# A change to a kernel

A Trainium2 kernel in raw Bass. Each change is traced through the code before it is run; then its result is given, and at the end why.

## The inputs

From the reference program:

~~~python
kernel_name = 'mk_xattn_ffn_d1_seqx_r2_c2380f'
_drawn_inputs = setup_inputs
def setup_inputs(seed: int=0):
    np.random.seed(seed)
    _w = jnp.asarray
    def _rec_inputs():
        import jax
        import jax.numpy as jnp
        _rk = jax.random.key(seed)
        x = -0.0003929 + 0.9999 * jax.random.normal(jax.random.fold_in(_rk, 1), (8, 512, 2048), jnp.float32)
        _lenS = 512 - jax.random.randint(jax.random.fold_in(_rk, 7), (8,), 0, max(1, 512 // 4) + 1, jnp.int32)
        _lenS2 = 512 - jax.random.randint(jax.random.fold_in(_rk, 8), (8,), 0, max(1, 512 // 4) + 1, jnp.int32)
        _ctx_4096P = jax.random.normal(jax.random.fold_in(_rk, 11), (8, 16, 2048), jnp.float32)
        _ctx_4096c = jax.random.dirichlet(jax.random.fold_in(_rk, 511), 0.3 * jnp.ones((16,), jnp.float32), (8, 512))
        _ctx_4096t = jnp.einsum('bsk,bkd->bsd', _ctx_4096c, _ctx_4096P)
        _ctx_4096t = _ctx_4096t * jax.lax.rsqrt(jnp.mean(jnp.square(_ctx_4096t)) + 1e-12) * 0.953939
        ctx_4096 = 2.81802e-05 + 1.00001 * (_ctx_4096t + 0.3 * jax.random.normal(jax.random.fold_in(_rk, 611), (8, 512, 2048), jnp.float32))
        return (x, ctx_4096)
    x, ctx_4096 = _rec_inputs()
    def _L0_xattn_setup():
        import jax, jax.numpy as jnp
        import numpy as np
        EMB_DIM = 256
        HEADS = 8
        key = jax.random.key(seed)
        kq, kk, kv = jax.random.split(key, 3)
        B, C, N = (8, EMB_DIM, 2048)
        q = jax.random.normal(kq, (B, C, N), dtype=jnp.float32)
        k = jax.random.normal(kk, (B, C, N), dtype=jnp.float32)
        v = jax.random.normal(kv, (B, C, N), dtype=jnp.float32)
        return {'q': q, 'k': k, 'v': v}
    _L0_xattn_all = _L0_xattn_setup()
    _L0_xattn_in = {k: v for k, v in _L0_xattn_all.items() if k in ()}
    del _L0_xattn_all
    def _L0_ffn_setup():
        import jax, jax.numpy as jnp
        import numpy as np
        LORA_SCALE = 16.0 / jnp.sqrt(16.0)
        TOP_K = 2
        key = jax.random.key(seed)
        k1, k2, k3, k4 = jax.random.split(key, 4)
        B_, S, D, O, E, R = (4, 1024, 2048, 2048, 4, 16)
        x = jax.random.normal(k1, (B_, S, D), dtype=jnp.float32)
        router_w = jax.random.normal(k2, (E, D), dtype=jnp.float32) * 0.02
        A = jax.random.normal(k3, (E, R, D), dtype=jnp.float32) * 0.02
        B = jax.random.normal(k4, (O,), dtype=jnp.float32)
        B = jax.random.normal(k4, (E, O, R), dtype=jnp.float32) * 0.02
        return {'x': x, 'router_w': router_w, 'A': A, 'B': B}
    _L0_ffn_all = _L0_ffn_setup()
    _L0_ffn_in = {k: v for k, v in _L0_ffn_all.items() if k in ('router_w', 'A', 'B')}
    del _L0_ffn_all
    return {'x': x, 'ctx_4096': ctx_4096, 'L0_ffn_router_w': _L0_ffn_in['router_w'], 'L0_ffn_A': _L0_ffn_in['A'], 'L0_ffn_B': _L0_ffn_in['B']}
def setup_inputs(seed=0):
    import zlib
    import numpy as np
    out = dict(_drawn_inputs(seed))
    spreads = {}
    factors = {}
    for name, (base, spread) in spreads.items():
        noise = np.random.default_rng([zlib.crc32(name.encode()), seed]).standard_normal(out[name].shape)
        drawn = base * np.exp(spread * noise) if base else spread * noise
        out[name] = jnp.asarray(drawn.astype(out[name].dtype))
    for name, factor in factors.items():
        out[name] = (out[name] * factor).astype(out[name].dtype)
    return out
~~~

## The kernel

This version passes the check below. Parts that the changes do not touch are left out, as marked.

~~~python
from contextlib import ExitStack
import concourse.bass as bass
from concourse import mybir
P = 128
ALU = mybir.AluOpType
ACT = mybir.ActivationFunctionType
AX = mybir.AxisListType
F32 = mybir.dt.float32
F32R = mybir.dt.float32r
BF16 = mybir.dt.bfloat16
EPS = 1e-5
LORA_SCALE = 4.0
G = 4
CH = 4
NCH = G * CH
DH = 64
E = 4
R = 16
ER = E * R
NQ = ER + E + 1
COL_SUM = ER + E
COL_SQ = 72
COL_BEATS = 74
COL_RANK = COL_BEATS + 2 * E * E
COL_GREC = COL_RANK + E
COL_GSCALE = COL_GREC + 2
COL_MID = COL_GSCALE + 2
VW = P + 2
C_IDENT = 0
C_ONES = P
C_ORDER = 2 * P
C_HALF = 2 * P + 2 * E * E
C_WIDTH = C_HALF + 2
def after(eng, sem, value):
    if value > 0:
        eng.wait_ge(sem, value)
def xattn_lora_moe_kernel(nc, x, xt, ctxt, wt, bt, consts, out):
    N = x.shape[-1]
    NT = x.shape[0] * x.shape[1] // P
    NP = NT // 2
    W = N // G
    H2 = N // 2
    assert W == CH * P and N == NCH * P and P == 2 * DH and NT % 2 == 0
    x_rows = x.rearrange("b c n -> (b c) n")
    FIRST = -8
    LAST = 4 * (NT - 1) + 29
    with ExitStack() as stack:
        def sb(name, shape, dt=F32):
            return stack.enter_context(nc.sbuf_tensor(name, shape, dt))
        def bank(name, shape=(P, 512)):
            return stack.enter_context(nc.psum_tensor(name, list(shape), F32))
        def sem(name):
            return stack.enter_context(nc.semaphore(name))
        ctx_sb = sb("ctx_sb", [P, 4, NCH // 2, VW, 2])
        ek_sb = sb("ek_sb", [P, 2, NCH, P])
        x_sb = sb("x_sb", [P, 4, N])
        y_sb = sb("y_sb", [P, 8, NCH, P])
# ... lines 58 to 62 left out
        max_n = sb("max_n", [P, 2, P])
# ... lines 64 to 94 left out
        b_hi = sb("b_hi", [P, N], F32R)
        b_lo = sb("b_lo", [P, N], F32R)
# ... lines 97 to 100 left out
        b_rows = sq_a[:].rearrange("p h n -> p (h n)")
        kv_ps = [bank("kv_ps0"), bank("kv_ps1")]
        raw_ps = [bank("raw_ps0", (P, 2, 256)), bank("raw_ps1", (P, 2, 256))]
        num_ps = bank("num_ps", (P, 2, 512))
        delta_ps = [bank("delta_ps0"), bank("delta_ps1")]
        max_ps = num_ps[:, 0, 3 * P:4 * P]
        ctx_landed = [sem(f"ctx_landed{i}") for i in range(4)]
        x_landed = [sem(f"x_landed{i}") for i in range(4)]
        y_landed = [sem(f"y_landed{i}") for i in range(8)]
        out_stored = [sem(f"out_stored{i}") for i in range(8)]
        last_stored = sem("last_stored")
# ... lines 112 to 115 left out
        kmaxT_done = sem("kmaxT_done")
        kv_done = sem("kv_done")
        num_done = sem("num_done")
        raw_done = sem("raw_done")
# ... lines 120 to 123 left out
        delta_done = sem("delta_done")
# ... lines 125 to 136 left out
        b_hi_made = sem("b_hi_made")
        max_made = sem("max_made")
        kmax_made = sem("kmax_made")
# ... lines 140 to 146 left out
        attn_made = sem("attn_made")
        out_made = sem("out_made")
        b_lo_made = sem("b_lo_made")
# ... lines 150 to 173 left out
        def tile_at(q, offset):
            t, g = divmod(q - offset, 4)
            return (t, g) if 0 <= t < NT else (None, g)
        def pair_at(q, offset):
            p, r = divmod(q - 4 - offset, 8)
            return p if r == 0 and 0 <= p < NP else None
        def delta_at(q):
            p, i = divmod(q - 21, 8)
            return (p, i) if 0 <= p < NP else (None, i)
        def chunks(g):
            return slice(g * CH, (g + 1) * CH)
        def cols(g):
            return slice(g * W, (g + 1) * W)
        def pair_slots(p):
            return slice(2 * (p % 4), 2 * (p % 4) + 2)
        block = stack.enter_context(nc.Block())
        @block.sync
        def _(sp):
            PIECES = 2
            CP = NCH // 2 // PIECES
            XW = N // PIECES
            YC = NCH // PIECES
# ... lines 196 to 205 left out
            def store(t, k):
                c = slice(k * YC, (k + 1) * YC)
                sp.dma_start(out[t, :, c, :].rearrange("p j c -> p (j c)"),
                             y_sb[:, t % 8, c, :].rearrange("p j c -> p (j c)")).then_inc(out_stored[t % 8], 16)
            def store_last(i):
                c = slice(2 * i, 2 * i + 2)
                sp.dma_start(out[NT - 2:NT, :, c, :].rearrange("t p j c -> p t (j c)"),
                             y_sb[:, pair_slots(NP - 1), c, :].rearrange("p t j c -> p t (j c)")
                             ).then_inc(last_stored, 16)
# ... lines 215 to 217 left out
            def quarters_done(q, offset):
                return min(q - offset + 1, 4 * NT)
# ... lines 220 to 231 left out
            STEP = 4 // PIECES
            for q in range(0, 4 * NT + 28, STEP):
                last = q + STEP - 1
                p, r = divmod(q - 26, 8)
                if 0 <= p < NP - 1:
                    t, k = 2 * p + r // STEP % 2, r // (2 * STEP)
                    after(sp, raw_done, quarters_done(q - 1, 7))
                    sp.wait_ge(out_made, 8 * p + 8 // PIECES * (k + 1))
                    store(t, k)
                t, r = divmod(q + 10, 4)
                if 3 <= t < NT:
                    after(sp, num_done, 4 * (t - 4) + r + STEP)
                    load_x(t, r // STEP)
                t, r = divmod(q, 4)
                if 2 <= t < NT:
                    after(sp, raw_done, quarters_done(q, 7))
                    if t >= 8:
                        sp.wait_ge(out_stored[t % 8], 16 * PIECES * (t // 8))
                    load_y(t, r // STEP)
                t, r = divmod(q + 16, 4)
                if t < NT:
                    sp.wait_ge(kv_done, 4 * (t - 4) + r + STEP)
                    load_ctx(t, r // STEP)
            for i in range(8):
                sp.wait_ge(out_made, 8 * (NP - 1) + i + 1)
                store_last(i)
            for k in range(8):
                uses = len(range(k, NT - 2, 8))
                sp.wait_ge(out_stored[k], 16 * PIECES * uses)
            sp.wait_ge(last_stored, 16 * 8)
        @block.gpsimd
        def _(pool):
            def shift(t, g):
                if t is None:
                    return
                if g == 0:
                    pool.wait_ge(row_made, t + 1)
                after(pool, kv_done, 4 * (t - 2) + g + 1)
                pool.tensor_tensor(ek_sb[:, t % 2, chunks(g), :].rearrange("p (a b) c -> p a b c", b=2),
                                   ctx_sb[:, t % 4, 2 * g:2 * g + 2, 1:P + 1, :].rearrange("p a c b -> p a b c"),
                                   kmax_row[:, t % 2, :].unsqueeze(1).unsqueeze(1).to_broadcast([P, 2, 2, P]),
                                   ALU.subtract).then_inc(shifted, 1)
            def add_x(t, g):
                if t is None:
                    return
                if g == 0:
                    pool.wait_ge(y_landed[t % 8], 32 * (t // 8 + 1))
                pool.wait_ge(attn_made, 4 * t + g + 1)
                y = y_sb[:, t % 8, chunks(g), :].rearrange("p j c -> p (j c)")
                pool.tensor_tensor(y, attnT[:, g, :], y, ALU.add).then_inc(x1_made, 1)
            def root1(q):
                t, g = tile_at(q, 0)
                if t is None or g:
                    return
                i = t % 4
                pool.wait_ge(var1e_made, t + 1)
                pool.tensor_tensor(rstd1[:, i:i + 1], var1e[:, i:i + 1], minus_half, ALU.pow).then_inc(rstd1_made, 1)
            def root2(q):
                p = pair_at(q, 13)
                if p is None:
                    return
                pool.wait_ge(negmean2_made, p + 1)
                pool.tensor_tensor(mean_sq[:], negmean2[:], negmean2[:], ALU.mult).then_inc(mean_sq_made, 1)
                pool.wait_ge(ex2_made, p + 1)
                pool.wait_ge(mean_sq_made, p + 1)
                pool.tensor_tensor(var2e[:], ex2[:], mean_sq[:], ALU.subtract).then_inc(var2e_made, 1)
                pool.wait_ge(var2e_made, p + 1)
                pool.tensor_tensor(rstd2[:], var2e[:], minus_half.to_broadcast([P, 2]),
                                   ALU.pow).then_inc(rstd2_made, 1)
# ... lines 301 to 304 left out
                pool.memset(kv_sb[h * DH:(h + 1) * DH, :, den:den + 1], 1.0).then_inc(kv_ones_made, 1)
                pool.wait_ge(kv_ones_made, h + 1)
            pool.wait_ge(cst_landed, 16)
            for q in range(FIRST, LAST + 1):
                root1(q)
                shift(*tile_at(q, -3))
                root2(q)
                add_x(*tile_at(q, 5))
        @block.tensor
        def _(pe):
            def turn_max(q):
                t, g = tile_at(q, -4)
                if t is None or g:
                    return
                pe.wait_ge(max_made, 4 * t + 4)
                after(pe, attn_made, 4 * (t - 3) + 3)
                pe.transpose(max_ps, max_n[:, t % 2, :], ident).then_inc(maxT_done, 1)
            def spread_kmax(q):
                t, g = tile_at(q, -3)
                if t is None or g:
                    return
                pe.wait_ge(kmax_made, t + 1)
                after(pe, kv_copied, 2 * t - 2)
                pe.transpose(kv_ps[t % 2][:, P:2 * P], kmax[:, t % 2:t % 2 + 1].to_broadcast([P, P]),
                             ident).then_inc(kmaxT_done, 1)
# ... lines 330 to 345 left out
            def numerator(t, g):
                if t is None:
                    return
                if g == 0:
                    pe.wait_ge(kv_copied, 2 * t + 2)
                    pe.wait_ge(kmax_made, min(t + 3, NT))
                if g % 2 == 0:
                    pe.wait_ge(q_made, 2 * t + g // 2 + 1)
                after(pe, attn_made, 4 * t + g)
                for j in range(CH):
                    c = g * CH + j
                    at = j % 2 * 2 * (DH + 1)
                    mm = pe.matmul(num_ps[:, j // 2, at:at + 2 * (DH + 1)], x_sb[:, t % 4, c * P:(c + 1) * P],
                                   kv_sb[:, t % 2, :], start=True, stop=True, skip_group_check=True)
                mm.then_inc(num_done, 1)
            def project(t, g):
                if t is None:
                    return
                p, odd = divmod(t, 2)
                if g == 0:
                    after(pe, lo_made, p - 1)
                    if t == 0:
                        pe.wait_ge(w_centred, 1)
                pe.wait_ge(x1_made, 4 * t + g + 1)
                for j in range(g * CH, (g + 1) * CH):
                    for half in range(2):
                        c = slice(half * DH, (half + 1) * DH)
                        mm = pe.matmul(raw_ps[p % 2][c, odd, 0:NQ], y_sb[:, t % 8, j, c], w_sb[:, j, :],
                                       start=(odd == 0 and j == 0), stop=(j == NCH - 1), skip_group_check=True)
                mm.then_inc(raw_done, 1)
            def fold_squares(q):
                t, g = tile_at(q, 10)
                if t is None or g:
                    return
                pe.wait_ge(sq_made, 2 * t + 2)
                after(pe, kv_copied, 2 * min(t + 2, NT))
                after(pe, row_made, min(t + 4, NT))
                for k in range(NCH // 4):
                    for s in range(4):
                        sq = sq_b if k >= 2 else sq_a[:, t % 2, :]
                        at = (4 * k + s) % 8 * P
                        mm = pe.matmul(kv_ps[(t + 1) % 2][32 * s:32 * s + 32, 2 * P:3 * P], ones[:, 0:32],
                                       sq[:, at:at + P], start=(k == 0), stop=(k == 3), skip_group_check=True)
                mm.then_inc(sq_folded, 1)
            def sum_squares(q):
                t, g = tile_at(q, 12)
                if t is None or g:
                    return
                p, odd = divmod(t, 2)
                pe.wait_ge(sq_summed, t + 1)
                pe.matmul(raw_ps[p % 2][:, odd, COL_SQ:COL_SQ + 2], sq_sum[:, t % 2, :], ones[:, 0:2],
                          start=False, stop=True, skip_group_check=True).then_inc(sq_done, 1)
            def turn_mid(q):
                p = pair_at(q, 15)
                if p is None:
                    return
                pe.wait_ge(mid_made, 2 * p + 2)
                for d in range(2):
                    pe.transpose(raw_ps[p % 2][:, d, COL_MID:COL_MID + P], mid[:, d, :], ident).then_inc(midT_done, 1)
            def delta(p, i):
                if p is None:
                    return
                if i == 0:
                    pe.wait_ge(lo_made, p + 1)
                    if p == 0:
                        pe.wait_ge(b_hi_made, 1)
                        pe.wait_ge(b_lo_made, 4)
                after(pe, out_made, 8 * p + i - 1)
                for k in range(2):
                    j = 2 * i + k
                    to = delta_ps[i % 2][:, k * 2 * P:(k + 1) * 2 * P]
                    pe.matmul(to, b_hi[:, j * P:(j + 1) * P], midT[:, p % 2, :], start=True, stop=False)
                    mm = pe.matmul(to, b_lo[:, j * P:(j + 1) * P], midT[:, p % 2, :], start=False, stop=True)
                mm.then_inc(delta_done, 1)
# ... lines 420 to 424 left out
            pe.wait_ge(cst_landed, 16)
            for _ in range(40):
                pe.transpose(raw_ps[0][:, 0, 0:P], ident, ident)
            for q in range(FIRST, LAST + 1):
                delta(*delta_at(q))
                turn_max(q)
                sum_squares(q)
                if q == 1:
                    sum_w()
                numerator(*tile_at(q, 5))
                spread_kmax(q)
                kv(*tile_at(q, 0))
                project(*tile_at(q, 7))
                fold_squares(q)
                turn_mid(q)
        @block.scalar
        def _(act):
            def spread_row(t):
                if not 0 <= t < NT:
                    return
                act.wait_ge(kmaxT_done, t + 1)
                after(act, shifted, 4 * (t - 1))
                act.activation(kmax_row[:, t % 2, :], kv_ps[t % 2][:, P:2 * P], ACT.Copy).then_inc(row_made, 1)
# ... lines 448 to 460 left out
            def keys(t, h):
                if not 0 <= t < NT:
                    return
                act.wait_ge(shifted, 4 * t + 2 * h + 2)
                k = ek_sb[:, t % 2, 8 * h:8 * h + 8, :].rearrange("p j c -> p (j c)")
                act.activation(k, k, ACT.Exp).then_inc(ek_made, 1)
            def queries(t, h):
                if not 0 <= t < NT:
                    return
                act.wait_ge(nbias1_made, t + 1)
                half = x_sb[:, t % 4, h * H2:(h + 1) * H2]
                act.activation(half, half, ACT.Exp, bias=nbias1[:, t % 4:t % 4 + 1],
                               scale=rstd1[:, t % 4:t % 4 + 1]).then_inc(q_made, 1)
            def square_x1(t, h):
                if not 0 <= t < NT:
                    return
                act.wait_ge(x1_made, 4 * t + 2 * h + 2)
                after(act, sq_folded, t if h else t - 1)
                if t == 0 and h == 0:
                    act.wait_ge(b_lo_made, 4)
                to = sq_b[:] if h else sq_a[:, t % 2, :]
                act.activation(to, y_sb[:, t % 8, 8 * h:8 * h + 8, :].rearrange("p j c -> p (j c)"),
                               ACT.Square).then_inc(sq_made, 1)
            def copy_kv(t):
                if not 0 <= t < NT:
                    return
                act.wait_ge(rz_made, 2 * t + 2)
                after(act, num_done, 4 * (t - 1))
                if t == 0:
                    act.wait_ge(kv_ones_made, 2)
                for h in range(2):
                    d = slice(h * DH, (h + 1) * DH)
                    act.activation(kv_sb[d, t % 2, h * (DH + 1):h * (DH + 1) + DH], kv_ps[t % 2][d, 1:DH + 1], ACT.Copy,
                                   scale=rz[d, t % 2:t % 2 + 1]).then_inc(kv_copied, 1)
            def copy_squares(t):
                if not 0 <= t < NT:
                    return
                act.wait_ge(sq_folded, t + 1)
                after(act, sq_done, t - 1)
                act.activation(sq_sum[:, t % 2, :], kv_ps[(t + 1) % 2][:, 2 * P:3 * P], ACT.Copy,
                               scale=1.0 / 32.0).then_inc(sq_summed, 1)
            def gate_exp(q):
                p = pair_at(q, 14)
                if p is None:
                    return
                act.wait_ge(rstd2_made, p + 1)
                act.wait_ge(below_made, p + 1)
                for d in range(2):
                    act.activation(gexp[:, d, :], below_max[:, d, :], ACT.Exp,
                                   scale=rstd2[:, d:d + 1]).then_inc(gexp_made, 1)
            def mid_high(q):
                p = pair_at(q, 16)
                if p is None:
                    return
                act.wait_ge(midT_done, 2 * p + 2)
                after(act, delta_done, 8 * (p - 1))
                act.activation(midT[:, p % 2, :].rearrange("p (d c) -> p d c", d=2),
                               raw_ps[p % 2][:, :, COL_MID:COL_MID + P], ACT.Copy).then_inc(hi_made, 1)
            act.wait_ge(cst_landed, 16)
            act.activation(junk[:, 0:P], ident, ACT.Exp).then_inc(tables_loaded, 1)
            act.wait_ge(tables_loaded, 1)
            for q in range(FIRST, LAST + 1):
                T, r = divmod(q, 4)
                if r == 0:
                    mid_high(q)
                    square_x1(T - 2, 0)
                    copy_kv(T - 1)
                    sum_x(T + 1)
                if r == 1:
                    keys(T, 1)
                    spread_row(T + 1)
                    square_x1(T - 2, 1)
                    queries(T - 1, 1)
                if r == 2:
                    gate_exp(q)
                    square_x(T + 1)
                if r == 3:
                    copy_squares(T - 2)
                    keys(T + 1, 0)
                    queries(T, 0)
                if q == 2:
                    act.wait_ge(w_summed, 1)
                    act.activation(w_mean[:], raw_ps[1][:, 0, 0:ER + E], ACT.Copy,
                                   scale=1.0 / N).then_inc(w_mean_made, 1)
                if q == 0:
                    act.wait_ge(b_landed, 16)
                    act.activation(b_hi[:], b_rows, ACT.Copy).then_inc(b_hi_made, 1)
        @block.vector
        def _(dve):
            def max_part(t, g):
                if t is None:
                    return
                if g == 0:
                    dve.wait_ge(ctx_landed[t % 4], 32 * (t // 4 + 1))
                    after(dve, maxT_done, t - 1)
                c = slice(g * 32, (g + 1) * 32)
                dve.tensor_reduce(max_n[:, t % 2, c], ctx_sb[:, t % 4, :, 1 + g * 32:33 + g * 32, :].rearrange("p a c b -> p c a b"), AX.XY,
                                  ALU.max).then_inc(max_made, 1)
            def max_whole(q):
                t, g = tile_at(q, -4)
                if t is None or g:
                    return
                dve.wait_ge(maxT_done, t + 1)
                after(dve, num_done, 4 * (t - 3) + 4)
                after(dve, kmaxT_done, t - 1)
                dve.tensor_reduce(kmax[:, t % 2:t % 2 + 1], max_ps, AX.X, ALU.max).then_inc(kmax_made, 1)
            def bn_part(t, g):
                if t is None or t % 2:
                    return
                if g == 0:
                    dve.wait_ge(x_landed[t % 4], 32 * (t // 4 + 1))
                dve.bn_stats(bn_parts[:, t % 4, g, :], x_sb[:, t % 4, cols(g)]).then_inc(bn_parts_made, 1)
            def ln1_mean(q):
                t, g = tile_at(q, -3)
                if t is None or g or t % 2 == 0:
                    return
                dve.wait_ge(x_summed, t // 2 + 1)
                dve.tensor_scalar(negmean1[:, t % 4:t % 4 + 1], x_sum[:, t % 4:t % 4 + 1], -1.0 / N, None,
                                  ALU.mult).then_inc(negmean1_made, 1)
            def ln1_var(q):
                t, g = tile_at(q, -1)
                if t is None or g:
                    return
                i = t % 4
                if t % 2:
                    dve.wait_ge(x_squared, t // 2 + 1)
                    dve.tensor_scalar(var1e[:, i:i + 1], x_sq[:, i:i + 1], 1.0 / N, EPS, ALU.mult,
                                      ALU.add).then_inc(var1e_made, 1)
                else:
                    dve.wait_ge(bn_parts_made, 2 * t + 4)
                    dve.bn_aggr(bn_out[:, i, :], bn_parts[:, i, :, :].rearrange("p g s -> p (g s)")).then_inc(bn_made, 1)
                    dve.wait_ge(bn_made, t // 2 + 1)
                    dve.tensor_scalar(var1e[:, i:i + 1], bn_out[:, i, 1:2], EPS, None, ALU.add).then_inc(var1e_made, 1)
            def ln1_bias(q):
                t, g = tile_at(q, 1)
                if t is None or g:
                    return
                i = t % 4
                dve.wait_ge(rstd1_made, t + 1)
                if t % 2:
                    dve.tensor_scalar(nbias1[:, i:i + 1], negmean1[:, i:i + 1], rstd1[:, i:i + 1], None,
                                      ALU.mult).then_inc(nbias1_made, 1)
                else:
                    dve.tensor_scalar(nbias1[:, i:i + 1], bn_out[:, i, 0:1], rstd1[:, i:i + 1], -1.0, ALU.mult,
                                      ALU.mult).then_inc(nbias1_made, 1)
            def kv_recip(q):
                t, g = tile_at(q, 4)
                if t is None or g:
                    return
                dve.wait_ge(kv_done, 4 * t + 4)
                after(dve, kv_copied, 2 * t - 2)
                for h in range(2):
                    d = slice(h * DH, (h + 1) * DH)
                    den = h * (DH + 1)
                    dve.reciprocal(rz[d, t % 2:t % 2 + 1], kv_ps[t % 2][d, den:den + 1]).then_inc(rz_made, 1)
            heads = num_ps[:, :, 0:4 * (DH + 1)].rearrange("p b (k w) -> p b k w", w=DH + 1)
            def normalise(t, g):
                if t is None:
                    return
                dve.wait_ge(num_done, 4 * t + g + 1)
                dve.reciprocal(rden[:], heads[:, :, :, DH]).then_inc(rden_made, 1)
                dve.wait_ge(rden_made, 4 * t + g + 1)
                after(dve, x1_made, 4 * (t - 1) + g + 1)
                dve.tensor_tensor(attnT[:, g, :].rearrange("p (b k d) -> p b k d", b=2, d=DH),
                                  heads[:, :, :, 0:DH], rden[:].unsqueeze(3).to_broadcast([P, 2, CH, DH]),
                                  ALU.mult).then_inc(attn_made, 1)
            def add_delta(p, i):
                if p is None:
                    return
                dve.wait_ge(delta_done, 8 * p + i + 1)
                y = y_sb[:, pair_slots(p), 2 * i:2 * i + 2, :]
                dve.tensor_tensor(y, delta_ps[i % 2][:].rearrange("p (j t c) -> p t j c", j=2, t=2), y,
                                  ALU.add).then_inc(out_made, 1)
            def gate_centre(p):
                raw = raw_ps[p % 2]
                dve.wait_ge(raw_done, 8 * p + 8)
                dve.wait_ge(sq_done, 2 * p + 2)
                dve.tensor_scalar(negmean2[:], raw[:, :, COL_SUM], -1.0 / N, None, ALU.mult).then_inc(negmean2_made, 1)
                dve.tensor_scalar(ex2[:], raw[:, :, COL_SQ], 1.0 / N, EPS, ALU.mult, ALU.add).then_inc(ex2_made, 1)
# ... lines 640 to 648 left out
            def centre_weights():
                dve.wait_ge(w_mean_made, 1)
                w = w_sb[:, :, 0:ER + E]
                dve.tensor_tensor(w, w, w_mean[:].unsqueeze(1).to_broadcast([P, NCH, ER + E]),
                                  ALU.subtract).then_inc(w_centred, 1)
            def beats(p):
                return raw_ps[p % 2][:, :, COL_BEATS:COL_BEATS + 2 * E * E].rearrange("p t (i j) -> p t i j", i=E)
            def gate_beats(p, part):
                dve.wait_ge(logits_made, p + 1)
                them = raw_ps[p % 2][:, :, ER:ER + E].unsqueeze(2).to_broadcast([P, 2, E, E])
                it = logits[:].unsqueeze(3).to_broadcast([P, 2, E, E])
                dve.tensor_tensor(beats(p)[:, :, :, part * E:(part + 1) * E], them, it,
                                  ALU.is_ge if part else ALU.is_gt).then_inc(beats_made, 1)
            def gate_mask(p):
                dve.wait_ge(beats_made, 2 * p + 2)
                dve.tensor_tensor(beats_m[:].rearrange("p t i j -> p t (i j)"),
                                  raw_ps[p % 2][:, :, COL_BEATS:COL_BEATS + 2 * E * E],
                                  order_mask.unsqueeze(1).to_broadcast([P, 2, 2 * E * E]),
                                  ALU.mult).then_inc(beats_masked, 1)
            def rank(p):
                return raw_ps[p % 2][:, :, COL_RANK:COL_RANK + E]
            def gate_rank(p):
                dve.wait_ge(beats_masked, p + 1)
                dve.tensor_reduce(rank(p), beats_m[:], AX.X, ALU.add).then_inc(rank_made, 1)
# ... lines 673 to 691 left out
            def gate_mid(p):
                dve.wait_ge(gates_made, p + 1)
                after(dve, midT_done, 2 * p)
                for d in range(2):
                    dve.tensor_tensor(
                        mid[:, d, :].rearrange("p (k e r) -> p k e r", k=2, e=E),
                        raw_ps[p % 2][:, d, 0:ER].rearrange("p (e r) -> p e r", e=E).unsqueeze(1)
                        .to_broadcast([P, 2, E, R]),
                        gates[:, d, :].unsqueeze(1).unsqueeze(3).to_broadcast([P, 2, E, R]),
                        ALU.mult).then_inc(mid_made, 1)
            def mid_low(q):
                p = pair_at(q, 16)
                if p is None:
                    return
                dve.wait_ge(hi_made, p + 1)
                rows = slice(ER, 2 * ER)
                low = midT[rows, p % 2, :].rearrange("p (d c) -> p d c", d=2)
                dve.tensor_tensor(low, raw_ps[p % 2][rows, :, COL_MID:COL_MID + P], low.bitcast(F32),
                                  ALU.subtract).then_inc(lo_made, 1)
            for q in range(FIRST, LAST + 1):
                early = q < 0
                if early:
                    max_whole(q)
                a, b, c = pair_at(q, 13), pair_at(q, 14), pair_at(q, 15)
                if b is not None:
                    gate_beats(b, 0)
                if c is not None:
                    gate_mid(c)
                max_part(*tile_at(q, -8))
                kv_recip(q)
                if a is not None:
                    gate_centre(a)
                if b is not None:
                    gate_beats(b, 1)
                    gate_mask(b)
                mid_low(q)
                bn_part(*tile_at(q, -5))
                add_delta(*delta_at(q))
                if a is not None:
                    gate_logits(a)
                if b is not None:
                    gate_rank(b)
                if not early:
                    max_whole(q)
                normalise(*tile_at(q, 5))
                if a is not None:
                    gate_below(a)
                if b is not None:
                    gate_select(b)
                    gate_sum(b)
                    gate_scale(b)
                ln1_mean(q)
                ln1_var(q)
                ln1_bias(q)
                if q == 4:
                    centre_weights()
                if 0 <= q < 4:
                    if q == 0:
                        dve.wait_ge(b_hi_made, 1)
                    dve.tensor_tensor(b_lo[:, cols(q)], b_rows[:, cols(q)], b_hi[:, cols(q)].bitcast(F32),
                                      ALU.subtract).then_inc(b_lo_made, 1)
_INS = ["x", "ctx_4096", "L0_ffn_router_w", "L0_ffn_A", "L0_ffn_B"]
def _layout(x, ctx, router_w, A, B):
    import numpy as np
# ... lines 756 to 776 left out
def kernel(**inputs):
# ... lines 778 to 784 left out
    for name, a in laid.items():
        a = np.ascontiguousarray(a)
        arrays[f"in_{name}_dram"] = a
        args.append(nc.dram_tensor(f"in_{name}_dram", a.shape, _mybir.dt.from_np(a.dtype), kind="ExternalInput").ap())
    shape = laid["xt"].shape
    args.append(nc.dram_tensor("out_0_dram", shape, _mybir.dt.float32, kind="ExternalOutput").ap())
# ... lines 791 to 795 left out
~~~

## The check

Each version is built for the chip and then run in the instruction-level simulator with its race detector on. The run must end, and the outputs must be finite and agree with the reference within bounds. A version can fail by a data race, a semaphore race, a deadlock, NaN or inf, wrong values, a read of memory that it has not written, or a refusal by the build. The simulator fills memory that was never written with NaN and refuses most reads of bytes that still belong to an earlier tile.

## Change 1, to the kernel above

~~~diff
--- before.py
+++ after.py
@@ -42,8 +42,8 @@
     H2 = N // 2
     assert W == CH * P and N == NCH * P and P == 2 * DH and NT % 2 == 0
     x_rows = x.rearrange("b c n -> (b c) n")
-    FIRST = -8
-    LAST = 4 * (NT - 1) + 29
+    FIRST = -10
+    LAST = 4 * NT + 20
     with ExitStack() as stack:
         def sb(name, shape, dt=F32):
             return stack.enter_context(nc.sbuf_tensor(name, shape, dt))
@@ -102,8 +102,8 @@
         kv_ps = [bank("kv_ps0"), bank("kv_ps1")]
         raw_ps = [bank("raw_ps0", (P, 2, 256)), bank("raw_ps1", (P, 2, 256))]
         num_ps = bank("num_ps", (P, 2, 512))
-        delta_ps = [bank("delta_ps0"), bank("delta_ps1")]
-        max_ps = num_ps[:, 0, 3 * P:4 * P]
+        delta_ps = bank("delta_ps", (P, 2, 512))
+        max_ps = delta_ps[:, 0, 0:P]
         ctx_landed = [sem(f"ctx_landed{i}") for i in range(4)]
         x_landed = [sem(f"x_landed{i}") for i in range(4)]
         y_landed = [sem(f"y_landed{i}") for i in range(8)]
@@ -174,12 +174,17 @@
         def tile_at(q, offset):
             t, g = divmod(q - offset, 4)
             return (t, g) if 0 <= t < NT else (None, g)
-        def pair_at(q, offset):
-            p, r = divmod(q - 4 - offset, 8)
+        def tile_in(q, offset):
+            t, g = divmod(q - offset, 4)
+            return t if g == 0 and 0 <= t < NT else None
+        def pair_in(q, offset):
+            p, r = divmod(q - offset, 8)
             return p if r == 0 and 0 <= p < NP else None
         def delta_at(q):
-            p, i = divmod(q - 21, 8)
+            p, i = divmod(q - 22, 8)
             return (p, i) if 0 <= p < NP else (None, i)
+        def adds_until(q):
+            return max(0, min((q - 22) // 2, 4 * NP))
         def chunks(g):
             return slice(g * CH, (g + 1) * CH)
         def cols(g):
@@ -208,7 +213,7 @@
                 sp.dma_start(out[t, :, c, :].rearrange("p j c -> p (j c)"),
                              y_sb[:, t % 8, c, :].rearrange("p j c -> p (j c)")).then_inc(out_stored[t % 8], 16)
             def store_last(i):
-                c = slice(2 * i, 2 * i + 2)
+                c = slice(4 * i, 4 * i + 4)
                 sp.dma_start(out[NT - 2:NT, :, c, :].rearrange("t p j c -> p t (j c)"),
                              y_sb[:, pair_slots(NP - 1), c, :].rearrange("p t j c -> p t (j c)")
                              ).then_inc(last_stored, 16)
@@ -235,8 +240,8 @@
                 p, r = divmod(q - 26, 8)
                 if 0 <= p < NP - 1:
                     t, k = 2 * p + r // STEP % 2, r // (2 * STEP)
-                    after(sp, raw_done, quarters_done(q - 1, 7))
-                    sp.wait_ge(out_made, 8 * p + 8 // PIECES * (k + 1))
+                    after(sp, raw_done, quarters_done(q - 1, 8))
+                    sp.wait_ge(out_made, 4 * p + 4 // PIECES * (k + 1))
                     store(t, k)
                 t, r = divmod(q + 10, 4)
                 if 3 <= t < NT:
@@ -244,7 +249,7 @@
                     load_x(t, r // STEP)
                 t, r = divmod(q, 4)
                 if 2 <= t < NT:
-                    after(sp, raw_done, quarters_done(q, 7))
+                    after(sp, raw_done, quarters_done(q, 8))
                     if t >= 8:
                         sp.wait_ge(out_stored[t % 8], 16 * PIECES * (t // 8))
                     load_y(t, r // STEP)
@@ -252,13 +257,13 @@
                 if t < NT:
                     sp.wait_ge(kv_done, 4 * (t - 4) + r + STEP)
                     load_ctx(t, r // STEP)
-            for i in range(8):
-                sp.wait_ge(out_made, 8 * (NP - 1) + i + 1)
+            for i in range(4):
+                sp.wait_ge(out_made, 4 * (NP - 1) + i + 1)
                 store_last(i)
             for k in range(8):
                 uses = len(range(k, NT - 2, 8))
                 sp.wait_ge(out_stored[k], 16 * PIECES * uses)
-            sp.wait_ge(last_stored, 16 * 8)
+            sp.wait_ge(last_stored, 16 * 4)
         @block.gpsimd
         def _(pool):
             def shift(t, g):
@@ -279,15 +284,13 @@
                 pool.wait_ge(attn_made, 4 * t + g + 1)
                 y = y_sb[:, t % 8, chunks(g), :].rearrange("p j c -> p (j c)")
                 pool.tensor_tensor(y, attnT[:, g, :], y, ALU.add).then_inc(x1_made, 1)
-            def root1(q):
-                t, g = tile_at(q, 0)
-                if t is None or g:
+            def root1(t):
+                if t is None:
                     return
                 i = t % 4
                 pool.wait_ge(var1e_made, t + 1)
                 pool.tensor_tensor(rstd1[:, i:i + 1], var1e[:, i:i + 1], minus_half, ALU.pow).then_inc(rstd1_made, 1)
-            def root2(q):
-                p = pair_at(q, 13)
+            def root2(p):
                 if p is None:
                     return
                 pool.wait_ge(negmean2_made, p + 1)
@@ -305,23 +308,22 @@
                 pool.memset(kv_sb[h * DH:(h + 1) * DH, :, den:den + 1], 1.0).then_inc(kv_ones_made, 1)
                 pool.wait_ge(kv_ones_made, h + 1)
             pool.wait_ge(cst_landed, 16)
-            for q in range(FIRST, LAST + 1):
-                root1(q)
-                shift(*tile_at(q, -3))
-                root2(q)
-                add_x(*tile_at(q, 5))
+            for q in range(FIRST, LAST + 1, 2):
+                root1(tile_in(q, 2))
+                root2(pair_in(q, 18))
+                for k in range(2):
+                    shift(*tile_at(q + k, -2))
+                    add_x(*tile_at(q + k, 6))
         @block.tensor
         def _(pe):
-            def turn_max(q):
-                t, g = tile_at(q, -4)
-                if t is None or g:
-                    return
-                pe.wait_ge(max_made, 4 * t + 4)
-                after(pe, attn_made, 4 * (t - 3) + 3)
+            def turn_max(t):
+                if t is None:
+                    return
+                pe.wait_ge(max_made, 2 * t + 2)
+                after(pe, out_made, adds_until(4 * t - 4))
                 pe.transpose(max_ps, max_n[:, t % 2, :], ident).then_inc(maxT_done, 1)
-            def spread_kmax(q):
-                t, g = tile_at(q, -3)
-                if t is None or g:
+            def spread_kmax(t):
+                if t is None:
                     return
                 pe.wait_ge(kmax_made, t + 1)
                 after(pe, kv_copied, 2 * t - 2)
@@ -348,7 +350,6 @@
                     return
                 if g == 0:
                     pe.wait_ge(kv_copied, 2 * t + 2)
-                    pe.wait_ge(kmax_made, min(t + 3, NT))
                 if g % 2 == 0:
                     pe.wait_ge(q_made, 2 * t + g // 2 + 1)
                 after(pe, attn_made, 4 * t + g)
@@ -373,9 +374,8 @@
                         mm = pe.matmul(raw_ps[p % 2][c, odd, 0:NQ], y_sb[:, t % 8, j, c], w_sb[:, j, :],
                                        start=(odd == 0 and j == 0), stop=(j == NCH - 1), skip_group_check=True)
                 mm.then_inc(raw_done, 1)
-            def fold_squares(q):
-                t, g = tile_at(q, 10)
-                if t is None or g:
+            def fold_squares(t):
+                if t is None:
                     return
                 pe.wait_ge(sq_made, 2 * t + 2)
                 after(pe, kv_copied, 2 * min(t + 2, NT))
@@ -387,16 +387,14 @@
                         mm = pe.matmul(kv_ps[(t + 1) % 2][32 * s:32 * s + 32, 2 * P:3 * P], ones[:, 0:32],
                                        sq[:, at:at + P], start=(k == 0), stop=(k == 3), skip_group_check=True)
                 mm.then_inc(sq_folded, 1)
-            def sum_squares(q):
-                t, g = tile_at(q, 12)
-                if t is None or g:
+            def sum_squares(t):
+                if t is None:
                     return
                 p, odd = divmod(t, 2)
                 pe.wait_ge(sq_summed, t + 1)
                 pe.matmul(raw_ps[p % 2][:, odd, COL_SQ:COL_SQ + 2], sq_sum[:, t % 2, :], ones[:, 0:2],
                           start=False, stop=True, skip_group_check=True).then_inc(sq_done, 1)
-            def turn_mid(q):
-                p = pair_at(q, 15)
+            def turn_mid(p):
                 if p is None:
                     return
                 pe.wait_ge(mid_made, 2 * p + 2)
@@ -410,10 +408,12 @@
                     if p == 0:
                         pe.wait_ge(b_hi_made, 1)
                         pe.wait_ge(b_lo_made, 4)
-                after(pe, out_made, 8 * p + i - 1)
+                if i % 2 == 0:
+                    after(pe, out_made, 4 * p + i // 2)
+                    after(pe, kmax_made, min((8 * p + i + 22) // 4 + 2, NT))
                 for k in range(2):
                     j = 2 * i + k
-                    to = delta_ps[i % 2][:, k * 2 * P:(k + 1) * 2 * P]
+                    to = delta_ps[:, i % 2, k * 2 * P:(k + 1) * 2 * P]
                     pe.matmul(to, b_hi[:, j * P:(j + 1) * P], midT[:, p % 2, :], start=True, stop=False)
                     mm = pe.matmul(to, b_lo[:, j * P:(j + 1) * P], midT[:, p % 2, :], start=False, stop=True)
                 mm.then_inc(delta_done, 1)
@@ -425,18 +425,22 @@
             pe.wait_ge(cst_landed, 16)
             for _ in range(40):
                 pe.transpose(raw_ps[0][:, 0, 0:P], ident, ident)
-            for q in range(FIRST, LAST + 1):
+            for q in range(FIRST, LAST + 1, 2):
+                turn_max(tile_in(q, -4))
+                numerator(*tile_at(q, 6))
                 delta(*delta_at(q))
-                turn_max(q)
-                sum_squares(q)
-                if q == 1:
+                delta(*delta_at(q + 1))
+                sum_squares(tile_in(q, 12))
+                turn_mid(pair_in(q, 20))
+                if q == 2:
                     sum_w()
-                numerator(*tile_at(q, 5))
-                spread_kmax(q)
-                kv(*tile_at(q, 0))
-                project(*tile_at(q, 7))
-                fold_squares(q)
-                turn_mid(q)
+                spread_kmax(tile_in(q, -4))
+                numerator(*tile_at(q + 1, 6))
+                for k in range(2):
+                    kv(*tile_at(q + k, 0))
+                for k in range(2):
+                    project(*tile_at(q + k, 8))
+                fold_squares(tile_in(q, 10))
         @block.scalar
         def _(act):
             def spread_row(t):
@@ -499,8 +503,7 @@
                 after(act, sq_done, t - 1)
                 act.activation(sq_sum[:, t % 2, :], kv_ps[(t + 1) % 2][:, 2 * P:3 * P], ACT.Copy,
                                scale=1.0 / 32.0).then_inc(sq_summed, 1)
-            def gate_exp(q):
-                p = pair_at(q, 14)
+            def gate_exp(p):
                 if p is None:
                     return
                 act.wait_ge(rstd2_made, p + 1)
@@ -508,8 +511,7 @@
                 for d in range(2):
                     act.activation(gexp[:, d, :], below_max[:, d, :], ACT.Exp,
                                    scale=rstd2[:, d:d + 1]).then_inc(gexp_made, 1)
-            def mid_high(q):
-                p = pair_at(q, 16)
+            def mid_high(p):
                 if p is None:
                     return
                 act.wait_ge(midT_done, 2 * p + 2)
@@ -519,30 +521,28 @@
             act.wait_ge(cst_landed, 16)
             act.activation(junk[:, 0:P], ident, ACT.Exp).then_inc(tables_loaded, 1)
             act.wait_ge(tables_loaded, 1)
-            for q in range(FIRST, LAST + 1):
-                T, r = divmod(q, 4)
-                if r == 0:
-                    mid_high(q)
+            for q in range(FIRST, LAST + 1, 2):
+                T = q // 4
+                if q % 4 == 0:
+                    copy_squares(T - 3)
+                    copy_kv(T - 1)
+                    keys(T, 0)
+                    spread_row(T + 1)
+                    mid_high(pair_in(q, 20))
                     square_x1(T - 2, 0)
-                    copy_kv(T - 1)
+                    queries(T - 1, 0)
                     sum_x(T + 1)
-                if r == 1:
+                else:
                     keys(T, 1)
-                    spread_row(T + 1)
                     square_x1(T - 2, 1)
+                    gate_exp(pair_in(q, 18))
                     queries(T - 1, 1)
-                if r == 2:
-                    gate_exp(q)
                     square_x(T + 1)
-                if r == 3:
-                    copy_squares(T - 2)
-                    keys(T + 1, 0)
-                    queries(T, 0)
-                if q == 2:
+                if q == 4:
                     act.wait_ge(w_summed, 1)
                     act.activation(w_mean[:], raw_ps[1][:, 0, 0:ER + E], ACT.Copy,
                                    scale=1.0 / N).then_inc(w_mean_made, 1)
-                if q == 0:
+                if q == 2:
                     act.wait_ge(b_landed, 16)
                     act.activation(b_hi[:], b_rows, ACT.Copy).then_inc(b_hi_made, 1)
         @block.vector
@@ -553,15 +553,14 @@
                 if g == 0:
                     dve.wait_ge(ctx_landed[t % 4], 32 * (t // 4 + 1))
                     after(dve, maxT_done, t - 1)
-                c = slice(g * 32, (g + 1) * 32)
-                dve.tensor_reduce(max_n[:, t % 2, c], ctx_sb[:, t % 4, :, 1 + g * 32:33 + g * 32, :].rearrange("p a c b -> p c a b"), AX.XY,
-                                  ALU.max).then_inc(max_made, 1)
-            def max_whole(q):
-                t, g = tile_at(q, -4)
-                if t is None or g:
+                c = slice(g * 32, g * 32 + DH)
+                dve.tensor_reduce(max_n[:, t % 2, c],
+                                  ctx_sb[:, t % 4, :, 1 + g * 32:1 + DH + g * 32, :].rearrange("p a c b -> p c a b"),
+                                  AX.XY, ALU.max).then_inc(max_made, 1)
+            def max_whole(t):
+                if t is None:
                     return
                 dve.wait_ge(maxT_done, t + 1)
-                after(dve, num_done, 4 * (t - 3) + 4)
                 after(dve, kmaxT_done, t - 1)
                 dve.tensor_reduce(kmax[:, t % 2:t % 2 + 1], max_ps, AX.X, ALU.max).then_inc(kmax_made, 1)
             def bn_part(t, g):
@@ -570,16 +569,14 @@
                 if g == 0:
                     dve.wait_ge(x_landed[t % 4], 32 * (t // 4 + 1))
                 dve.bn_stats(bn_parts[:, t % 4, g, :], x_sb[:, t % 4, cols(g)]).then_inc(bn_parts_made, 1)
-            def ln1_mean(q):
-                t, g = tile_at(q, -3)
-                if t is None or g or t % 2 == 0:
+            def ln1_mean(t):
+                if t is None or t % 2 == 0:
                     return
                 dve.wait_ge(x_summed, t // 2 + 1)
                 dve.tensor_scalar(negmean1[:, t % 4:t % 4 + 1], x_sum[:, t % 4:t % 4 + 1], -1.0 / N, None,
                                   ALU.mult).then_inc(negmean1_made, 1)
-            def ln1_var(q):
-                t, g = tile_at(q, -1)
-                if t is None or g:
+            def ln1_var(t):
+                if t is None:
                     return
                 i = t % 4
                 if t % 2:
@@ -591,9 +588,8 @@
                     dve.bn_aggr(bn_out[:, i, :], bn_parts[:, i, :, :].rearrange("p g s -> p (g s)")).then_inc(bn_made, 1)
                     dve.wait_ge(bn_made, t // 2 + 1)
                     dve.tensor_scalar(var1e[:, i:i + 1], bn_out[:, i, 1:2], EPS, None, ALU.add).then_inc(var1e_made, 1)
-            def ln1_bias(q):
-                t, g = tile_at(q, 1)
-                if t is None or g:
+            def ln1_bias(t):
+                if t is None:
                     return
                 i = t % 4
                 dve.wait_ge(rstd1_made, t + 1)
@@ -603,9 +599,8 @@
                 else:
                     dve.tensor_scalar(nbias1[:, i:i + 1], bn_out[:, i, 0:1], rstd1[:, i:i + 1], -1.0, ALU.mult,
                                       ALU.mult).then_inc(nbias1_made, 1)
-            def kv_recip(q):
-                t, g = tile_at(q, 4)
-                if t is None or g:
+            def kv_recip(t):
+                if t is None:
                     return
                 dve.wait_ge(kv_done, 4 * t + 4)
                 after(dve, kv_copied, 2 * t - 2)
@@ -627,9 +622,9 @@
             def add_delta(p, i):
                 if p is None:
                     return
-                dve.wait_ge(delta_done, 8 * p + i + 1)
-                y = y_sb[:, pair_slots(p), 2 * i:2 * i + 2, :]
-                dve.tensor_tensor(y, delta_ps[i % 2][:].rearrange("p (j t c) -> p t j c", j=2, t=2), y,
+                dve.wait_ge(delta_done, 8 * p + i + 2)
+                y = y_sb[:, pair_slots(p), 2 * i:2 * i + 4, :]
+                dve.tensor_tensor(y, delta_ps[:].rearrange("p b (j t c) -> p t (b j) c", j=2, t=2), y,
                                   ALU.add).then_inc(out_made, 1)
             def gate_centre(p):
                 raw = raw_ps[p % 2]
@@ -699,8 +694,7 @@
                         .to_broadcast([P, 2, E, R]),
                         gates[:, d, :].unsqueeze(1).unsqueeze(3).to_broadcast([P, 2, E, R]),
                         ALU.mult).then_inc(mid_made, 1)
-            def mid_low(q):
-                p = pair_at(q, 16)
+            def mid_low(p):
                 if p is None:
                     return
                 dve.wait_ge(hi_made, p + 1)
@@ -708,48 +702,42 @@
                 low = midT[rows, p % 2, :].rearrange("p (d c) -> p d c", d=2)
                 dve.tensor_tensor(low, raw_ps[p % 2][rows, :, COL_MID:COL_MID + P], low.bitcast(F32),
                                   ALU.subtract).then_inc(lo_made, 1)
-            for q in range(FIRST, LAST + 1):
-                early = q < 0
-                if early:
-                    max_whole(q)
-                a, b, c = pair_at(q, 13), pair_at(q, 14), pair_at(q, 15)
-                if b is not None:
-                    gate_beats(b, 0)
-                if c is not None:
-                    gate_mid(c)
-                max_part(*tile_at(q, -8))
-                kv_recip(q)
+            for q in range(FIRST, LAST + 1, 2):
+                a, b = pair_in(q, 16), pair_in(q, 18)
+                kv_recip(tile_in(q, 4))
+                max_whole(tile_in(q, -4))
+                ln1_mean(tile_in(q, -2))
+                normalise(*tile_at(q, 6))
+                add_delta(*delta_at(q))
+                normalise(*tile_at(q + 1, 6))
+                mid_low(pair_in(q, 20))
                 if a is not None:
                     gate_centre(a)
                 if b is not None:
-                    gate_beats(b, 1)
-                    gate_mask(b)
-                mid_low(q)
-                bn_part(*tile_at(q, -5))
-                add_delta(*delta_at(q))
+                    gate_rank(b)
+                max_part(*tile_at(q, -8))
                 if a is not None:
                     gate_logits(a)
-                if b is not None:
-                    gate_rank(b)
-                if not early:
-                    max_whole(q)
-                normalise(*tile_at(q, 5))
-                if a is not None:
                     gate_below(a)
+                    gate_beats(a, 0)
+                    gate_beats(a, 1)
+                    gate_mask(a)
                 if b is not None:
                     gate_select(b)
                     gate_sum(b)
                     gate_scale(b)
-                ln1_mean(q)
-                ln1_var(q)
-                ln1_bias(q)
+                    gate_mid(b)
+                for k in range(2):
+                    bn_part(*tile_at(q + k, -4))
+                ln1_var(tile_in(q, 0))
+                ln1_bias(tile_in(q, 2))
+                if q == 6:
+                    centre_weights()
                 if q == 4:
-                    centre_weights()
-                if 0 <= q < 4:
-                    if q == 0:
-                        dve.wait_ge(b_hi_made, 1)
-                    dve.tensor_tensor(b_lo[:, cols(q)], b_rows[:, cols(q)], b_hi[:, cols(q)].bitcast(F32),
-                                      ALU.subtract).then_inc(b_lo_made, 1)
+                    dve.wait_ge(b_hi_made, 1)
+                    for g in range(4):
+                        dve.tensor_tensor(b_lo[:, cols(g)], b_rows[:, cols(g)], b_hi[:, cols(g)].bitcast(F32),
+                                          ALU.subtract).then_inc(b_lo_made, 1)
 _INS = ["x", "ctx_4096", "L0_ffn_router_w", "L0_ffn_A", "L0_ffn_B"]
 def _layout(x, ctx, router_w, A, B):
     import numpy as np
~~~

### Trace

1. Hunks in the diff's order.
- `FIRST=-10`, `LAST=4*NT+20`; every compute loop steps q by 2.
- `delta_ps` becomes one (P, 2, 512) tensor; `max_ps` moves from `num_ps` to `delta_ps[:, 0, 0:P]`.
- New `tile_in`, `pair_in` and `adds_until`; `delta_at` offset is 22.
- SP: `store_last` takes 4 chunks, `out_made` counts 4 per pair, `quarters_done` offset is 8, `last_stored` target is 64.
- Pool: `root1` 2, `root2` 18, `shift` -2, `add_x` 6.
- PE: `turn_max` waits `max_made` 2t+2 and `out_made`; the numerator loses its `kmax_made` wait; `delta` gains `out_made` and `kmax_made` waits; new order.
- ACT: two phases per tile, b_hi at q=2, w_mean at q=4.
- DVE: 64-wide `max_part`, `max_whole` without `num_done`, two-bank `add_delta`, gates regrouped, b_lo at q=4, centring at q=6.

2. Range. NT = 8*512/128 = 32 and NP = 16, so q runs -10..148. The last `delta(15,7)` needs q=149, reached as `delta_at(q + 1)` at 148. `add_delta(15,6)` is at 148. The last numerator is index 133, project 135, fold 134, `sum_squares` 136 and `turn_mid(15)` 140. First, `max_part(0)` is at -8. Nothing is cut off.

3. PSUM space. kv 2 + raw 2 + num 2 + delta 2 = 8 banks of 2 KiB, as before.

4. Is `max_ps` safe beside delta? `turn_max(t)` at q=4t-4 waits `adds_until(q)=(q-22)//2`. Adds from earlier iterations sit at 22, 24, ..., q-2, which is (q-22)/2 of them. At t=8, q=28, that is 3 adds (22, 24, 26), all issued by DVE before its iteration 28. In the other direction, delta at q=8p+i+22 waits `kmax_made` q//4+2. At q=28 that is 9, so `max_whole(8)` has read bank 0. At q=30 it is again 9. From q=120 on it is 32 = NT. DVE runs `max_whole` before `add_delta` in an iteration, so no cycle arises.

5. Can `turn_max(t)` overwrite `max_ps` under `max_whole(t-1)`? PE's earlier `spread_kmax(t-1)` has `pe.wait_ge(kmax_made, t + 1)` with argument t-1, so `kmax_made` t is met first. The removed numerator wait guarded only the old placement in `num_ps`, and nothing of max remains in that bank.

6. Delta double bank. Even i waits `out_made` 4p+i//2, meaning all earlier adds; odd i follows it in PE order. `add_delta` waits 8p+i+2, so both halves are complete. (p=1, i=2): delta waits 5, the add waits `delta_done` 12. The view `p b (j t c) -> p t (b j) c` has b step 512 and j step 256 with count 2, so (b j) merges into step 256, count 4. The operand is [P,2,4,128], matching y slots 2 by chunks 2i..2i+3. It has one PSUM input and one SBUF input. `heads` already spans two banks, and the Trainium skill's advanced-details page says trn2 allows one instruction to read several PSUM banks.

7. `max_part`: g is 0 or 2, columns 0:64 and 64:128, context columns 1:65 and 65:129 of 130. That gives 2 increments per tile, and the wait is 2t+2. The WAR wait `maxT_done` t-1 covers t-2, the same slot.

8. Does `kv_ps` still avoid conflicts? `spread_kmax(t)` at 4t-4 waits `kv_copied` 2t-2, which is `copy_kv(t-2)` on ACT at 4t-4. That needs `kv_recip(t-2)`, first on DVE at 4t-4, which needs `kv(t-2,3)` from PE iteration 4t-6. ACT's preceding `copy_squares(t-4)` needs the fold of PE 4t-6. No cycle. `fold_squares(t)` at 4t+10 uses bank (t+1)%2 and waits copies through t+1 and row t+3, both ACT 4t+8; the kv group t+2 is in the other bank. `copy_squares(t)` at 4t+12 precedes `keys(t+3,0)` on ACT. The kv body's lines are left out, but its consumption of exponentiated keys ties it to those keys, and ACT is strict FIFO.

9. Zero region of `raw_ps`. The PSUM page says a first matmul clears a bank's bits per quadrant. Project starts only at odd=0, j=0 of a pair, q=8p+8; `sum_squares(2p)` at 8p+12 and (2p+1) at 8p+16 use `start=False` afterwards. `project(2p)` waits `lo_made` p-1, so `mid_low(p-2)` at 8p+4 is past. The warmup transposes end before project, and `sum_w` at 2 is read at 4, before raw_ps[1] is projected at 16.

10. Gate chain for pair p, even q. `sum_squares(2p+1)` at 8p+16 comes before `numerator(q+1)`. DVE's `normalise(q+1)` then precedes `gate_centre`, and both get PE results without needing each other. `root2` at 8p+18 and `gate_exp` at 8p+18 precede what `gate_select` needs; `gate_mid` is at 8p+18 and `turn_mid` at 8p+20. `mid_high` follows `spread_row` on ACT, whose `spread_kmax` follows `turn_mid` on PE. `mid_low` then `delta` at 8p+22. `gate_rank` waits `beats_masked`, `gate_mask` waits `beats_made` 2p+2. gate_below, gate_logits, gate_scale, gate_select and gate_sum are left out.

11. LayerNorm. `sum_x` 4t-4, `square_x` and `ln1_mean` 4t-2, `bn_part` 4t-4..4t-1, `ln1_var` 4t, `root1` and `ln1_bias` 4t+2, `queries` 4t+4 and 4t+6, numerator from 4t+6. For t=2, the `bn_parts_made` wait of 8 equals two even tiles of four. square_x and sum_x are left out.

12. Keys and values. `spread_row(t)` 4t-4, `shift(t,*)` 4t-2..4t+1, `keys(t,0)` 4t, `keys(t,1)` 4t+2, kv 4t..4t+3. Could ACT at 4t wait on Pool work beyond reach? It needs `shifted` 4t+2, from Pool iteration 4t-2, which needs only `row_made` t+1 from ACT 4t-4.

13. Squares. `add_x(t,1)` is Pool iteration 4t+6, `square_x1(t,0)` 4t+8; `add_x(t,3)` 4t+8, `square_x1(t,1)` 4t+10, and the fold is last in PE 4t+10. `fold(t)` over `copy_squares(t-2)`: PE's `sum_squares(t-2)` waited `sq_summed` t-1 at 4t+4.

14. SP. A store at 8p+26 waits `out_made` 4p+2, adds at 8p+22 and 8p+24; k=1 waits 4p+4, adds through 8p+28, at 8p+30. `load_y(8)` at q=32 waits `out_stored[0]` 32; tile 0's stores were issued at 26 and 30. For tile 9 they were at 28 and 32, before 36. `load_x` at q waits numerator index q+1, in PE iteration q. The last stores wait 61..64, cover chunks 0:4..12:16, and 4*16=64 matches.

15. Startup. b_hi ACT 2, b_lo DVE 4, `square_x1(0,0)` ACT 8 waits `b_lo_made` 4 before reusing `sq_a`. w_mean ACT 4, centring DVE 6, project 8.

16. No fault was met. The riskiest access is `max_ps` inside delta bank 0, closed by `after(pe, out_made, adds_until(4 * t - 4))` and the `kmax_made` wait in `delta`. The remaining doubt is the helpers not printed and their slot reuse under the new order. The forecast is a pass.

Verdict before the run: it passes the check (chance of passing: 83 in 100).

### Result

The version passed the check. It also gave the right result on a Trainium2 chip.

## Why change 1 passed

A near version failed with a data race:

~~~text
PsumBankConflict: PSUM bank conflict (core 0): DVE READ(delta_ps) and the earlier PE WRITE(delta_ps) both use PSUM bank 6, partitions 0-31, and nothing orders them: the earlier instruction is PE instruction #548 and engine DVE is only synchronized with PE instructions through #540.
Prior Instruction I-2080 :  PE Matmult out=[dt.float32@delta_ps_set+256:[[1024, 128], [1, 256]]] in=[dt.float32r@midT_set:[[512, 128], [1, 256]], dt.float32r@b_lo_set+640:[[2048, 128], [1, 128]]] start_tensor_calc=False stop_tensor_calc=True tile_size=(128, 128) tile_position=(0, 0)  update:S[delta_done]++1
[cut]
~~~

From that version to this one:

~~~diff
--- before.py
+++ after.py
@@ -411,5 +411,5 @@
                 if i % 2 == 0:
                     after(pe, out_made, 4 * p + i // 2)
-                    after(pe, kmax_made, min((8 * p + i + 22) // 4 + 1, NT))
+                    after(pe, kmax_made, min((8 * p + i + 22) // 4 + 2, NT))
                 for k in range(2):
                     j = 2 * i + k
~~~

`max_ps` is now `delta_ps[:, 0, 0:P]`, so bank 0 of `delta_ps` is shared by `turn_max`, `max_whole` and the deltas with even i. In PE's loop `turn_max(t)` at q=4t-4 is followed by `delta` in the same iteration, before `spread_kmax(t)` with its own wait for `kmax_made` t+1. Only the delta's wait keeps it from writing while `max_whole(t)` still reads. With t = q//4+1 it must be q//4+2.

For p=0, i=2, q is 24 and `turn_max(7)` has just issued. The passing line waits for 8, which `max_whole(7)` gives; the near version's `+ 1` waits for 7, which `max_whole(6)` already gave. At i=0 (q=22) the short wait does no harm, since `spread_kmax(6)` waited for 7.

The message fits: the PE write goes to `delta_ps_set+256` from `b_lo_set+640`, so j=5, i=2, k=1, and `midT_set` at offset 0 means an even p. The DVE reader is not named; it is likely `max_whole`, synchronized with PE only through #540. The opposite direction is held by `adds_until`. The kernel before the change kept `max_ps` in `num_ps`, guarded by `pe.wait_ge(kmax_made, min(t + 3, NT))` in the numerator.

The deciding rule is in the message, that nothing orders two engines on one bank; the Trainium skill's PSUM page says the same per bank and quadrant.

The trace in hindsight. The forecast was right. Step 4 decided it: it put `kmax_made` at 9 for q=28, exactly what `max_whole(8)` delivers, and counted three adds before `turn_max(8)`. Step 5 added the order between successive maxima.

Step 12 is false in "which needs only `row_made` t+1": `shift` also has `after(pool, kv_done, 4 * (t - 2) + g + 1)`, up to 4t-6 for g=1. `kv(t-2,1)` gives that in PE iteration 4t-8. In Pool's order `add_x(t-2,0)` also stands before `shift(t,1)` and waits for `attn_made` 4(t-2)+1, from `normalise(t-2,0)` in DVE iteration 4t-2 and the numerator in PE iteration 4t-2. None of these needs ACT's iteration 4t, so no cycle follows.

Step 1 is loose in saying that `delta` gains an `out_made` wait: it already had `after(pe, out_made, 8 * p + i - 1)`, which the change replaces. Only the `kmax_made` wait is new there.

Step 8 rested on the unprinted body of kv, step 10 on the unprinted gate helpers and step 11 on square_x and sum_x. The passing run, and the right result on the chip, settle the doubt left in step 16.

To carry over. When a scratch region moves into a PSUM bank that another producer writes, work out for each producer's loop index which read must be finished, and check the wait's count at the iteration where both are issued, before any later instruction's wait can cover it.
